# A change to a kernel

A Trainium2 kernel in Tile for eight cores. Each change is traced through the code before it is run; then its result is given, and at the end why.

## The inputs

From the reference program:

~~~python
kernel_name = 'mk_xattn_seq_d1_seqx_r4_661fa9'
~~~

The reference program's inputs, by name, type and shape, before any split over the cores:

~~~text
x: bfloat16 [32, 256, 256]
ctx_768: bfloat16 [32, 256, 192]
L0_xattn_Wq1: bfloat16 [256, 1024]
L0_xattn_Wk1: bfloat16 [256, 1024]
L0_xattn_Wv1: bfloat16 [256, 1024]
L0_xattn_Wo1: bfloat16 [1024, 256]
L0_xattn_bo1: bfloat16 [256]
L0_xattn_Wq2: bfloat16 [256, 1024]
L0_xattn_Wk2: bfloat16 [192, 1024]
L0_xattn_Wv2: bfloat16 [192, 1024]
L0_xattn_Wo2: bfloat16 [1024, 256]
L0_xattn_bo2: bfloat16 [256]
L0_xattn_Wp: bfloat16 [256, 2048]
L0_xattn_bp: bfloat16 [2048]
L0_xattn_W2: bfloat16 [1024, 256]
L0_xattn_b2: bfloat16 [256]
L0_xattn_g1: bfloat16 [256]
L0_xattn_be1: bfloat16 [256]
L0_xattn_g2: bfloat16 [256]
L0_xattn_be2: bfloat16 [256]
L0_xattn_g3: bfloat16 [256]
L0_xattn_be3: bfloat16 [256]
~~~

## The kernel

This version passes the check below.

~~~python
import concourse.bass as bass
from concourse import mybir
from concourse.masks import make_identity
ACT = mybir.ActivationFunctionType
ALU = mybir.AluOpType
F32 = mybir.dt.float32
BF = mybir.dt.bfloat16
NB = 4
H = 16
EPS = 1e-5
P = "L0_xattn_"
def input_shard_spec():
    c = ("core_a", "core_b", "hbm")
    return {"x": (c, None, None), "ctx_768": (c, None, None)}
def kernel(tc, ins, outs):
    nc = tc.nc
    out = outs[0]
    pe, act, dve, pool, sp = nc.tensor, nc.scalar, nc.vector, nc.gpsimd, nc.sync
    with (
        tc.sbuf_pool(name="const", bufs=1) as cp,
        tc.sbuf_pool(name="work", bufs=2) as wp,
        tc.sbuf_pool(name="att", bufs=2) as ap_,
        tc.psum_pool(name="ps", bufs=1) as ps,
    ):
        x_sb = cp.tile([128, NB, 2, 256], BF, name="x_sb")
        c_sb = cp.tile([128, NB, 2, 192], BF, name="c_sb")
        for b in range(NB):
            sp.dma_start(out=x_sb[:, b], in_=ins["x"][b].rearrange("(t p) d -> p t d", p=128))
        def wload(name, eng, kp=128):
            w = ins[P + name]
            K, N = w.shape
            t = cp.tile([kp, K // kp, N], BF, name="w_" + name)
            eng.dma_start(out=t[:], in_=w[:, :].rearrange("(k p) n -> p k n", p=kp))
            return t
        def colload(name, n):
            t0 = cp.tile([128, n], BF, name="cb_" + name)
            with nc.allow_non_contiguous_dma(reason="tiny column vectors"):
                pool.dma_start(out=t0[:], in_=ins[P + name][:].rearrange("(k p) -> p k", p=128))
            t = cp.tile([128, n], F32, name="cf_" + name)
            pool.tensor_copy(t[:], t0[:])
            return t
        def rowload(name):
            t = cp.tile([128, 256], BF, name="rb_" + name)
            pool.dma_start(out=t[:], in_=ins[P + name][:].partition_broadcast(128))
            return t
        ident = cp.tile([128, 128], BF, name="ident")
        make_identity(nc, ident[:])
        mhalf = cp.tile([128, 1], F32, name="mhalf")
        dve.memset(mhalf[:], -0.5)
        g1, be1 = colload("g1", 2), colload("be1", 2)
        Wq1 = wload("Wq1", act)
        Wk1 = wload("Wk1", sp)
        Wv1 = wload("Wv1", act)
        for b in range(NB):
            sp.dma_start(out=c_sb[:, b], in_=ins["ctx_768"][b].rearrange("(t p) d -> p t d", p=128))
        bo1 = rowload("bo1")
        Wk2 = wload("Wk2", sp, 96)
        Wv2 = wload("Wv2", sp, 96)
        Wo1 = wload("Wo1", sp)
        Wq2 = wload("Wq2", sp)
        g2, be2 = colload("g2", 2), colload("be2", 2)
        bo2 = rowload("bo2")
        Wo2 = wload("Wo2", sp)
        Wp = wload("Wp", sp)
        W2 = wload("W2", sp)
        g3, be3 = colload("g3", 2), colload("be3", 2)
        bp = colload("bp", 16)
        b2 = rowload("b2")
        def big(dt=F32):
            n = 1024 if dt == F32 else 2048
            return ps.tile([128, n], dt, name="big", tag="big", bufs=3)
        def layernorm_T(src, g, be, hT, col0):
            pt = big(BF)
            for t in range(2):
                st = wp.tile([128, 6], F32, name="st", bufs=4)
                dve.bn_stats(st[:], src[:, t])
                mv = wp.tile([128, 2], F32, name="mv", bufs=4)
                dve.bn_aggr(mv[:], st[:])
                rs = wp.tile([128, 1], F32, name="rs", bufs=4)
                ve = wp.tile([128, 1], F32, name="ve", bufs=4)
                pool.tensor_scalar_add(ve[:], mv[:, 1:2], EPS)
                pool.tensor_tensor(rs[:], ve[:], mhalf[:], ALU.pow)
                h = wp.tile([128, 256], BF, name="h", bufs=4)
                pool.tensor_scalar(h[:], src[:, t], mv[:, 0:1], rs[:], ALU.subtract, ALU.mult)
                for k in range(2):
                    pe.transpose(pt[:, k * 256 + t * 128:k * 256 + t * 128 + 128], h[:, k * 128:(k + 1) * 128], ident[:])
            for k in range(2):
                dve.tensor_scalar(hT[:, k, col0:col0 + 256], pt[:, k * 256:(k + 1) * 256],
                                  g[:, k:k + 1], be[:, k:k + 1], ALU.mult, ALU.add)
        def projT(W, rhs, nk, dst, evac):
            for half in range(2):
                pt = big()
                for m in range(4):
                    mm = half * 4 + m
                    for k in range(nk):
                        pe.matmul(pt[:, m * 256:(m + 1) * 256], W[:, k, mm * 128:(mm + 1) * 128], rhs[:, k],
                                  start=(k == 0), stop=(k == nk - 1))
                evac(dst[:, half * 4:half * 4 + 4].rearrange("p a b -> p (a b)"), pt[:])
        def projV(W, lhs, nk, dst, evac):
            for t in range(2):
                pt = big()
                for half in range(2):
                    for k in range(nk):
                        pe.matmul(pt[:, half * 512:(half + 1) * 512], lhs[:, k, t * 128:(t + 1) * 128],
                                  W[:, k, half * 512:(half + 1) * 512], start=(k == 0), stop=(k == nk - 1))
                evac(dst[:, t, :, 0:64], pt[:].rearrange("p (h d) -> p h d", d=64))
        def attention(qT, kT, V, Wo, resid, dst):
            oT = ap_.tile([128, 8, 256], BF, name="oT")
            for grp in ((0, 1, 2), (3, 4, 5), (6, 7)):
                pv = [ps.tile([128, 512], F32, name="pv", tag="pv", bufs=2) for _ in range(2)]
                n = 2 * len(grp)
                for gi, p in enumerate(grp):
                    S = big()
                    S4 = S[:].rearrange("p (h k q) -> p h k q", h=2, k=2)
                    for kt in range(2):
                        for h in range(2):
                            pe.matmul(S4[:, h, kt], kT[64 * h:64 * h + 64, p, kt * 128:(kt + 1) * 128],
                                      qT[64 * h:64 * h + 64, p], start=True, stop=True)
                    E = ap_.tile([128, 2, 2, 256], BF, name="E", bufs=4)
                    act.activation(E[:].rearrange("p h k q -> p (h k q)"), S[:], ACT.Exp, scale=0.125)
                    for qt in range(2):
                        for h in range(2):
                            c0 = (2 * gi + h) * 65
                            for kt in range(2):
                                pe.matmul(pv[qt][:, c0:c0 + 65], E[:, h, kt, qt * 128:(qt + 1) * 128],
                                          V[:, kt, 2 * p + h], start=(kt == 0), stop=(kt == 1))
                o = ap_.tile([128, 2, 384], BF, name="o", bufs=3)
                for qt in range(2):
                    v3 = pv[qt][:, 0:n * 65].rearrange("p (h d) -> p h d", d=65)
                    rc = wp.tile([128, 8], F32, name="rc", bufs=4)
                    dve.reciprocal(rc[:, 0:n], v3[:, :, 64])
                    dve.tensor_tensor(o[:, qt, 0:n * 64].rearrange("p (h d) -> p h d", d=64), v3[:, :, 0:64],
                                      rc[:, 0:n].unsqueeze(2).broadcast_to([128, n, 64]), ALU.mult)
                pt = big(BF)
                for gi in range(len(grp)):
                    for qt in range(2):
                        c0 = gi * 256 + qt * 128
                        pe.transpose(pt[:, c0:c0 + 128], o[:, qt, gi * 128:(gi + 1) * 128], ident[:])
                dve.tensor_copy(oT[:, grp[0]:grp[0] + len(grp)].rearrange("p a b -> p (a b)"), pt[:, 0:n * 128])
            pt = big()
            for qt in range(2):
                for c in range(8):
                    pe.matmul(pt[:, qt * 256:(qt + 1) * 256], oT[:, c, qt * 128:(qt + 1) * 128], Wo[:, c],
                              start=(c == 0), stop=(c == 7))
            dve.tensor_tensor(dst.rearrange("p a b -> p (a b)"), pt[:, 0:512], resid.rearrange("p a b -> p (a b)"), ALU.add)
        def ev_a(o, i):
            act.copy(o, i)
        def ev_v(o, i):
            dve.tensor_copy(o, i)
        x2b = cp.tile([128, NB, 2, 256], F32, name="x2b")
        h3T = cp.tile([128, 2, NB * 256], BF, name="h3T")
        for b in range(NB):
            hT = wp.tile([128, 2, 256], BF, name="hT")
            layernorm_T(x_sb[:, b], g1, be1, hT, 0)
            qT = ap_.tile([128, 8, 256], BF, name="qT")
            kT = ap_.tile([128, 8, 256], BF, name="kT")
            V = ap_.tile([128, 2, H, 65], BF, name="V")
            pool.memset(V[:, :, :, 64:65], 1.0)
            projT(Wq1, hT, 2, qT, ev_v)
            projT(Wk1, hT, 2, kT, ev_v)
            projV(Wv1, hT, 2, V, ev_v)
            xb = wp.tile([128, 2, 256], F32, name="xb")
            pool.tensor_tensor(xb[:], x_sb[:, b], bo1[:].unsqueeze(1).broadcast_to([128, 2, 256]), ALU.add)
            x1 = wp.tile([128, 2, 256], F32, name="x1")
            attention(qT, kT, V, Wo1, xb[:], x1[:])
            cT = wp.tile([96, 2, 256], BF, name="cT")
            pt = big(BF)
            for t in range(2):
                for k in range(2):
                    c0 = k * 256 + t * 128
                    pe.transpose(pt[0:96, c0:c0 + 128], c_sb[:, b, t, k * 96:(k + 1) * 96], ident[:])
            dve.tensor_copy(cT[:].rearrange("p a b -> p (a b)"), pt[0:96, 0:512])
            kT2 = ap_.tile([128, 8, 256], BF, name="kT2")
            V2 = ap_.tile([128, 2, H, 65], BF, name="V2")
            pool.memset(V2[:, :, :, 64:65], 1.0)
            projT(Wk2, cT, 2, kT2, ev_v)
            projV(Wv2, cT, 2, V2, ev_v)
            h2T = wp.tile([128, 2, 256], BF, name="h2T")
            layernorm_T(x1[:], g2, be2, h2T, 0)
            qT2 = ap_.tile([128, 8, 256], BF, name="qT2")
            projT(Wq2, h2T, 2, qT2, ev_v)
            x1b = wp.tile([128, 2, 256], F32, name="x1b")
            pool.tensor_tensor(x1b[:], x1[:], bo2[:].unsqueeze(1).broadcast_to([128, 2, 256]), ALU.add)
            x2 = wp.tile([128, 2, 256], F32, name="x2")
            attention(qT2, kT2, V2, Wo2, x1b[:], x2[:])
            layernorm_T(x2[:], g3, be3, h3T, b * 256)
            pool.tensor_tensor(x2b[:, b], x2[:], b2[:].unsqueeze(1).broadcast_to([128, 2, 256]), ALU.add)
        mine = cp.tile([128, NB, 2, 256], BF, name="mine")
        every = cp.tile([128, 8, NB * 512], BF, name="every")
        for g in range(2):
            rhs = [h3T[:, k, g * 512:(g + 1) * 512] for k in range(2)]
            fT = ap_.tile([128, 8, 512], BF, name="fT", bufs=1)
            for m in range(8):
                pt = big()
                for half in range(2):
                    mm = m + 8 * half
                    for k in range(2):
                        pe.matmul(pt[:, half * 512:(half + 1) * 512], Wp[:, k, mm * 128:(mm + 1) * 128], rhs[k],
                                  start=(k == 0), stop=(k == 1))
                ge = wp.tile([128, 512], BF, name="ge", bufs=3)
                act.activation(ge[:], pt[:, 512:1024], ACT.Gelu, bias=bp[:, 8 + m:9 + m])
                dve.scalar_tensor_tensor(fT[:, m], pt[:, 0:512], bp[:, m:m + 1], ge[:], ALU.add, ALU.mult)
            for bb in range(2):
                b = 2 * g + bb
                pt = big()
                for t in range(2):
                    for c in range(8):
                        pe.matmul(pt[:, t * 256:(t + 1) * 256], fT[:, c, bb * 256 + t * 128:bb * 256 + t * 128 + 128], W2[:, c],
                                  start=(c == 0), stop=(c == 7))
                dve.tensor_tensor(mine[:, b].rearrange("p a b -> p (a b)"), pt[:, 0:512],
                                  x2b[:, b].rearrange("p a b -> p (a b)"), ALU.add)
        with tc.collective(replica_groups=[list(range(8))], shared_outs=[every[:]], sems=1) as cc:
            (recv,) = cc.sems
            cc.remote_dma_broadcast_einops(every[:], mine[:].rearrange("p b t d -> p (b t d)"), remote_sem=recv,
                                           repeat="R p f -> S p R f")
            cc.wait_inc(recv, 16, acquire=[every[:]])
        e5 = every[:].rearrange("p r (b t d) -> p r b t d", b=NB, t=2)
        for r in range(8):
            for b in range(NB):
                eng = (sp, act)[b % 2]
                eng.dma_start(out=out[4 * r + b].rearrange("(t p) d -> p t d", p=128), in_=e5[:, r, b])
~~~

## The check

Each version is built for the chip and then run in the instruction-level simulator with its race detector on. The run must end, and the outputs must be finite and agree with the reference within bounds. A version can fail by a data race, a semaphore race, a deadlock, NaN or inf, wrong values, a read of memory that it has not written, or a refusal by the build. The simulator fills memory that was never written with NaN and refuses most reads of bytes that still belong to an earlier tile. Tile gives a tile its slot at its first write; tiles of one tag take their slots in the order in which the code first writes them, while other ready work may be reordered; a deadlock over slots is found when the kernel is built.

## Change 1, to the kernel above

~~~diff
--- before.py
+++ after.py
@@ -1,5 +1,6 @@
 import concourse.bass as bass
 from concourse import mybir
+from concourse.libnrt import PhysicalAddress, get_dma_mask_from_physical, logical_to_physical_core_id
 from concourse.masks import make_identity
 ACT = mybir.ActivationFunctionType
 ALU = mybir.AluOpType
@@ -9,6 +10,7 @@
 H = 16
 EPS = 1e-5
 P = "L0_xattn_"
+GROUPS = ((0, 1, 2), (3, 4, 5), (6, 7))
 def input_shard_spec():
     c = ("core_a", "core_b", "hbm")
     return {"x": (c, None, None), "ctx_768": (c, None, None)}
@@ -20,202 +22,445 @@
         tc.sbuf_pool(name="const", bufs=1) as cp,
         tc.sbuf_pool(name="work", bufs=2) as wp,
         tc.sbuf_pool(name="att", bufs=2) as ap_,
-        tc.psum_pool(name="ps", bufs=1) as ps,
     ):
-        x_sb = cp.tile([128, NB, 2, 256], BF, name="x_sb")
-        c_sb = cp.tile([128, NB, 2, 192], BF, name="c_sb")
-        for b in range(NB):
-            sp.dma_start(out=x_sb[:, b], in_=ins["x"][b].rearrange("(t p) d -> p t d", p=128))
-        def wload(name, eng, kp=128):
-            w = ins[P + name]
-            K, N = w.shape
-            t = cp.tile([kp, K // kp, N], BF, name="w_" + name)
-            eng.dma_start(out=t[:], in_=w[:, :].rearrange("(k p) n -> p k n", p=kp))
-            return t
-        def colload(name, n):
-            t0 = cp.tile([128, n], BF, name="cb_" + name)
-            with nc.allow_non_contiguous_dma(reason="tiny column vectors"):
-                pool.dma_start(out=t0[:], in_=ins[P + name][:].rearrange("(k p) -> p k", p=128))
-            t = cp.tile([128, n], F32, name="cf_" + name)
-            pool.tensor_copy(t[:], t0[:])
-            return t
-        def rowload(name):
-            t = cp.tile([128, 256], BF, name="rb_" + name)
-            pool.dma_start(out=t[:], in_=ins[P + name][:].partition_broadcast(128))
-            return t
-        ident = cp.tile([128, 128], BF, name="ident")
-        make_identity(nc, ident[:])
-        mhalf = cp.tile([128, 1], F32, name="mhalf")
-        dve.memset(mhalf[:], -0.5)
-        g1, be1 = colload("g1", 2), colload("be1", 2)
-        Wq1 = wload("Wq1", act)
-        Wk1 = wload("Wk1", sp)
-        Wv1 = wload("Wv1", act)
-        for b in range(NB):
-            sp.dma_start(out=c_sb[:, b], in_=ins["ctx_768"][b].rearrange("(t p) d -> p t d", p=128))
-        bo1 = rowload("bo1")
-        Wk2 = wload("Wk2", sp, 96)
-        Wv2 = wload("Wv2", sp, 96)
-        Wo1 = wload("Wo1", sp)
-        Wq2 = wload("Wq2", sp)
-        g2, be2 = colload("g2", 2), colload("be2", 2)
-        bo2 = rowload("bo2")
-        Wo2 = wload("Wo2", sp)
-        Wp = wload("Wp", sp)
-        W2 = wload("W2", sp)
-        g3, be3 = colload("g3", 2), colload("be3", 2)
-        bp = colload("bp", 16)
-        b2 = rowload("b2")
-        def big(dt=F32):
-            n = 1024 if dt == F32 else 2048
-            return ps.tile([128, n], dt, name="big", tag="big", bufs=3)
-        def layernorm_T(src, g, be, hT, col0):
-            pt = big(BF)
-            for t in range(2):
-                st = wp.tile([128, 6], F32, name="st", bufs=4)
-                dve.bn_stats(st[:], src[:, t])
-                mv = wp.tile([128, 2], F32, name="mv", bufs=4)
-                dve.bn_aggr(mv[:], st[:])
-                rs = wp.tile([128, 1], F32, name="rs", bufs=4)
-                ve = wp.tile([128, 1], F32, name="ve", bufs=4)
-                pool.tensor_scalar_add(ve[:], mv[:, 1:2], EPS)
-                pool.tensor_tensor(rs[:], ve[:], mhalf[:], ALU.pow)
-                h = wp.tile([128, 256], BF, name="h", bufs=4)
-                pool.tensor_scalar(h[:], src[:, t], mv[:, 0:1], rs[:], ALU.subtract, ALU.mult)
-                for k in range(2):
-                    pe.transpose(pt[:, k * 256 + t * 128:k * 256 + t * 128 + 128], h[:, k * 128:(k + 1) * 128], ident[:])
-            for k in range(2):
-                dve.tensor_scalar(hT[:, k, col0:col0 + 256], pt[:, k * 256:(k + 1) * 256],
-                                  g[:, k:k + 1], be[:, k:k + 1], ALU.mult, ALU.add)
-        def projT(W, rhs, nk, dst, evac):
-            for half in range(2):
-                pt = big()
-                for m in range(4):
-                    mm = half * 4 + m
-                    for k in range(nk):
-                        pe.matmul(pt[:, m * 256:(m + 1) * 256], W[:, k, mm * 128:(mm + 1) * 128], rhs[:, k],
-                                  start=(k == 0), stop=(k == nk - 1))
-                evac(dst[:, half * 4:half * 4 + 4].rearrange("p a b -> p (a b)"), pt[:])
-        def projV(W, lhs, nk, dst, evac):
-            for t in range(2):
-                pt = big()
-                for half in range(2):
-                    for k in range(nk):
-                        pe.matmul(pt[:, half * 512:(half + 1) * 512], lhs[:, k, t * 128:(t + 1) * 128],
-                                  W[:, k, half * 512:(half + 1) * 512], start=(k == 0), stop=(k == nk - 1))
-                evac(dst[:, t, :, 0:64], pt[:].rearrange("p (h d) -> p h d", d=64))
-        def attention(qT, kT, V, Wo, resid, dst):
-            oT = ap_.tile([128, 8, 256], BF, name="oT")
-            for grp in ((0, 1, 2), (3, 4, 5), (6, 7)):
-                pv = [ps.tile([128, 512], F32, name="pv", tag="pv", bufs=2) for _ in range(2)]
-                n = 2 * len(grp)
-                for gi, p in enumerate(grp):
-                    S = big()
-                    S4 = S[:].rearrange("p (h k q) -> p h k q", h=2, k=2)
-                    for kt in range(2):
-                        for h in range(2):
-                            pe.matmul(S4[:, h, kt], kT[64 * h:64 * h + 64, p, kt * 128:(kt + 1) * 128],
-                                      qT[64 * h:64 * h + 64, p], start=True, stop=True)
-                    E = ap_.tile([128, 2, 2, 256], BF, name="E", bufs=4)
-                    act.activation(E[:].rearrange("p h k q -> p (h k q)"), S[:], ACT.Exp, scale=0.125)
+        psum = {}
+        with tc.block(name="main", schedule_with_timeline_sim=True):
+            everyone = [list(range(8))]
+            every = cp.tile([128, 8, NB, 512], BF, name="every")
+            counts = cp.tile([128, 8], F32, name="counts")
+            x_sb = cp.tile([128, NB, 2, 256], BF, name="x_sb")
+            c_sb = cp.tile([128, NB, 2, 192], BF, name="c_sb")
+            mine = x_sb
+            def xload(b):
+                sp.dma_start(out=x_sb[:, b], in_=ins["x"][b].rearrange("(t p) d -> p t d", p=128))
+            def cload(b):
+                sp.dma_start(out=c_sb[:, b], in_=ins["ctx_768"][b].rearrange("(t p) d -> p t d", p=128))
+            def wload(name, eng, kp=128, split=1):
+                w = ins[P + name]
+                K, N = w.shape
+                t = cp.tile([kp, K // kp, N], BF, name="w_" + name)
+                n = N // split
+                for s in range(split):
+                    eng.dma_start(out=t[:, :, s * n:(s + 1) * n],
+                                  in_=w[:, s * n:(s + 1) * n].rearrange("(k p) n -> p k n", p=kp))
+                return t
+            def colload(name, n, eng):
+                t0 = cp.tile([128, n], BF, name="cb_" + name)
+                with nc.allow_non_contiguous_dma(reason="tiny column vectors"):
+                    eng.dma_start(out=t0[:], in_=ins[P + name][:].rearrange("(k p) -> p k", p=128))
+                t = cp.tile([128, n], F32, name="cf_" + name)
+                pool.tensor_copy(t[:], t0[:])
+                return t
+            def rowload(name, eng):
+                t = cp.tile([128, 256], BF, name="rb_" + name)
+                eng.dma_start(out=t[:], in_=ins[P + name][:].partition_broadcast(128))
+                return t
+            xload(0)
+            g1, be1 = colload("g1", 2, act), colload("be1", 2, act)
+            ident = cp.tile([128, 128], BF, name="ident")
+            make_identity(nc, ident[:])
+            mhalf = cp.tile([128, 2], F32, name="mhalf")
+            dve.memset(mhalf[:], -0.5)
+            Wq1 = wload("Wq1", act)
+            Wk1 = wload("Wk1", sp)
+            Wv1 = wload("Wv1", act)
+            xload(1)
+            cload(0)
+            Wk2 = wload("Wk2", sp, 96)
+            Wv2 = wload("Wv2", sp, 96)
+            Wo1 = wload("Wo1", sp)
+            bo1 = rowload("bo1", sp)
+            g2, be2 = colload("g2", 2, sp), colload("be2", 2, sp)
+            Wq2 = wload("Wq2", sp)
+            xload(2)
+            cload(1)
+            bo2 = rowload("bo2", sp)
+            Wo2 = wload("Wo2", sp)
+            g3, be3 = colload("g3", 2, sp), colload("be3", 2, sp)
+            xload(3)
+            cload(2)
+            cload(3)
+            Wp = wload("Wp", sp)
+            W2 = wload("W2", sp)
+            bp = colload("bp", 16, sp)
+            b2 = rowload("b2", sp)
+            x1s = {}
+            xb = cp.tile([128, NB, 2, 256], F32, name="xb")
+            x2b = xb
+            h3T = cp.tile([128, 2, NB * 256], BF, name="h3T")
+            att_in, oTs = {}, {}
+            rcs = cp.tile([128, NB, 2, 8, 4], F32, name="rcs")
+            def evac(o, i, who):
+                if who == "a":
+                    act.copy(o, i)
+                else:
+                    dve.tensor_copy(o, i)
+            with tc.psum_pool(name="ps", bufs=1) as ps, tc.manual_schedule(engines={mybir.EngineType.PE}):
+                def fill(dt=F32):
+                    return psum["fill"](dt)
+                psum["fill"] = lambda dt: ps.tile([128, 512 if dt == F32 else 1024], dt, name="f", tag="f", bufs=4)
+                def ln_stats(src):
+                    mv = wp.tile([128, 2, 2], F32, name="mv", bufs=4)
+                    for t in range(2):
+                        st = wp.tile([128, 6], F32, name="st", bufs=4)
+                        dve.bn_stats(st[:], src[:, t])
+                        dve.bn_aggr(mv[:, t], st[:])
+                    ve = wp.tile([128, 2], F32, name="ve", bufs=4)
+                    rs = wp.tile([128, 2], F32, name="rs", bufs=4)
+                    pool.tensor_scalar_add(ve[:], mv[:, :, 1], EPS)
+                    pool.tensor_tensor(rs[:], ve[:], mhalf[:], ALU.pow)
+                    h = wp.tile([128, 2, 256], BF, name="h", bufs=4)
+                    for t in range(2):
+                        dve.tensor_scalar(h[:, t], src[:, t], mv[:, t, 0:1], rs[:, t:t + 1], ALU.subtract, ALU.mult)
+                    return h
+                def ln_T(h, g, be, hT, col0):
+                    pt = fill(BF)
+                    for k in range(2):
+                        for t in range(2):
+                            c0 = k * 256 + t * 128
+                            pe.transpose(pt[:, c0:c0 + 128], h[:, t, k * 128:(k + 1) * 128], ident[:])
+                    for k in range(2):
+                        dve.tensor_scalar(hT[:, k, col0:col0 + 256], pt[:, k * 256:(k + 1) * 256],
+                                          g[:, k:k + 1], be[:, k:k + 1], ALU.mult, ALU.add)
+                def projT(W, rhs, dst):
+                    def one(j, who):
+                        pt = fill()
+                        for m in range(2):
+                            mm = 2 * j + m
+                            for k in range(2):
+                                pe.matmul(pt[:, m * 256:(m + 1) * 256], W[:, k, mm * 128:(mm + 1) * 128], rhs[:, k],
+                                          start=(k == 0), stop=(k == 1))
+                        evac(dst[:, 2 * j:2 * j + 2].rearrange("p a b -> p (a b)"), pt[:], who)
+                    return [(0.525, lambda who, j=j: one(j, who)) for j in range(4)]
+                def projV(W, lhs, dst):
+                    def one(t, half, who):
+                        pt = fill()
+                        for k in range(2):
+                            pe.matmul(pt[:], lhs[:, k, t * 128:(t + 1) * 128], W[:, k, half * 512:(half + 1) * 512],
+                                      start=(k == 0), stop=(k == 1))
+                        evac(dst[:, t, half * 8:half * 8 + 8, 0:64], pt[:].rearrange("p (h d) -> p h d", d=64), who)
+                    return [(0.525, lambda who, t=t, half=half: one(t, half, who)) for half in range(2) for t in range(2)]
+                def newV(name):
+                    V = ap_.tile([128, 2, H, 65], BF, name=name)
+                    pool.memset(V[:, :, :, 64:65], 1.0)
+                    return V
+                def stA(b):
+                    h = ln_stats(x_sb[:, b])
+                    pool.tensor_tensor(xb[:, b, 0], x_sb[:, b, 0], bo1[:], ALU.add)
+                    pool.tensor_tensor(xb[:, b, 1], x_sb[:, b, 1], bo1[:], ALU.add)
+                    hT = wp.tile([128, 2, 256], BF, name="hT")
+                    qT = ap_.tile([128, 8, 256], BF, name="qT")
+                    kT = ap_.tile([128, 8, 256], BF, name="kT")
+                    V = newV("V")
+                    att_in[b, 1] = (qT, kT, V)
+                    qs, ks, vs = projT(Wq1, hT, qT), projT(Wk1, hT, kT), projV(Wv1, hT, V)
+                    return [(0.26, lambda who: ln_T(h, g1, be1, hT, 0))] + qs + ks + vs
+                def stKV2(b):
+                    cT = wp.tile([96, 2, 256], BF, name="cT")
+                    qT = ap_.tile([128, 8, 256], BF, name="qT2")
+                    kT = ap_.tile([128, 8, 256], BF, name="kT2")
+                    V = newV("V2")
+                    att_in[b, 2] = (qT, kT, V)
+                    def ct(who):
+                        pt = fill(BF)
+                        for t in range(2):
+                            for k in range(2):
+                                c0 = k * 256 + t * 128
+                                pe.transpose(pt[0:96, c0:c0 + 128], c_sb[:, b, t, k * 96:(k + 1) * 96], ident[:])
+                        evac(cT[:].rearrange("p a b -> p (a b)"), pt[0:96, 0:512], "v")
+                    return [(0.26, ct)] + projT(Wk2, cT, kT) + projV(Wv2, cT, V)
+                def oproj(oT, Wo, qt, resid, dst):
+                    pt = fill()
+                    for c in range(8):
+                        pe.matmul(pt[:, 0:256], oT[:, c, qt * 128:(qt + 1) * 128], Wo[:, c], start=(c == 0), stop=(c == 7))
+                    dve.tensor_tensor(dst[:, qt], pt[:, 0:256], resid[:, qt], ALU.add)
+                def stO1(b):
+                    x1 = wp.tile([128, 2, 256], F32, name="x1", bufs=3)
+                    hs = {}
+                    def o(qt):
+                        oproj(oTs[b, 1], Wo1, qt, xb[:, b], x1)
+                        if qt == 1:
+                            hs["h"] = ln_stats(x1)
+                            x1b = wp.tile([128, 2, 256], F32, name="x1b", bufs=3)
+                            for t in range(2):
+                                pool.tensor_tensor(x1b[:, t], x1[:, t], bo2[:], ALU.add)
+                            x1s[b] = x1b
+                    return [(1.05, lambda who: o(0)), (1.05, lambda who: o(1))], hs
+                def stQ2(b, hs):
+                    h2T = wp.tile([128, 2, 256], BF, name="h2T")
+                    return [(0.26, lambda who: ln_T(hs["h"], g2, be2, h2T, 0))] + projT(Wq2, h2T, att_in[b, 2][0])
+                def stO2(b):
+                    x2 = wp.tile([128, 2, 256], F32, name="x2")
+                    hs = {}
+                    def o(qt):
+                        oproj(oTs[b, 2], Wo2, qt, x1s[b], x2)
+                        if qt == 1:
+                            hs["h"] = ln_stats(x2)
+                            for t in range(2):
+                                pool.tensor_tensor(x2b[:, b, t], x2[:, t], b2[:], ALU.add)
+                    return ([(1.05, lambda who: o(0)), (1.05, lambda who: o(1))],
+                            [(0.26, lambda who: ln_T(hs["h"], g3, be3, h3T, b * 256))])
+                def du_S(b, layer, j):
+                    qT, kT, V = att_in[b, layer]
+                    Es = []
+                    Ss = [ps.tile([128, 2, 2, 256], F32, name="s", tag="s", bufs=2) for _ in range(2)]
+                    for i, S in enumerate(Ss):
+                        p = 2 * j + i
+                        for kt in range(2):
+                            for h in range(2):
+                                pe.matmul(S[:, h, kt], kT[64 * h:64 * h + 64, p, kt * 128:(kt + 1) * 128],
+                                          qT[64 * h:64 * h + 64, p], start=True, stop=True)
+                    for S in Ss:
+                        E = ap_.tile([128, 2, 2, 256], BF, name="E", bufs=4)
+                        act.activation(E[:].rearrange("p h k q -> p (h k q)"), S[:].rearrange("p h k q -> p (h k q)"),
+                                       ACT.Exp, scale=0.125)
+                        Es.append(E)
+                    return Es
+                def du_PV(b, layer, p, E):
+                    V = att_in[b, layer][2]
+                    pv = ps.tile([128, 512], F32, name="pv", tag="f", bufs=4)
                     for qt in range(2):
                         for h in range(2):
-                            c0 = (2 * gi + h) * 65
+                            c0 = (2 * qt + h) * 65
                             for kt in range(2):
-                                pe.matmul(pv[qt][:, c0:c0 + 65], E[:, h, kt, qt * 128:(qt + 1) * 128],
-                                          V[:, kt, 2 * p + h], start=(kt == 0), stop=(kt == 1))
-                o = ap_.tile([128, 2, 384], BF, name="o", bufs=3)
-                for qt in range(2):
-                    v3 = pv[qt][:, 0:n * 65].rearrange("p (h d) -> p h d", d=65)
-                    rc = wp.tile([128, 8], F32, name="rc", bufs=4)
-                    dve.reciprocal(rc[:, 0:n], v3[:, :, 64])
-                    dve.tensor_tensor(o[:, qt, 0:n * 64].rearrange("p (h d) -> p h d", d=64), v3[:, :, 0:64],
-                                      rc[:, 0:n].unsqueeze(2).broadcast_to([128, n, 64]), ALU.mult)
-                pt = big(BF)
-                for gi in range(len(grp)):
+                                pe.matmul(pv[:, c0:c0 + 65], E[:, h, kt, qt * 128:(qt + 1) * 128], V[:, kt, 2 * p + h],
+                                          start=(kt == 0), stop=(kt == 1))
+                    v3 = pv[:, 0:260].rearrange("p (a d) -> p a d", d=65)
+                    rc = rcs[:, b, layer - 1, p]
+                    dve.reciprocal(rc, v3[:, :, 64])
+                    o = ap_.tile([128, 2, 128], BF, name="o", bufs=4)
+                    dve.tensor_tensor(o[:].rearrange("p q (h d) -> p (q h) d", d=64), v3[:, :, 0:64],
+                                      rc.unsqueeze(2).broadcast_to([128, 4, 64]), ALU.mult)
+                    return pv, o
+                def du_T(b, layer, p, pv, o):
+                    tt = pv[:, 384:512].bitcast(BF)
                     for qt in range(2):
-                        c0 = gi * 256 + qt * 128
-                        pe.transpose(pt[:, c0:c0 + 128], o[:, qt, gi * 128:(gi + 1) * 128], ident[:])
-                dve.tensor_copy(oT[:, grp[0]:grp[0] + len(grp)].rearrange("p a b -> p (a b)"), pt[:, 0:n * 128])
-            pt = big()
-            for qt in range(2):
-                for c in range(8):
-                    pe.matmul(pt[:, qt * 256:(qt + 1) * 256], oT[:, c, qt * 128:(qt + 1) * 128], Wo[:, c],
-                              start=(c == 0), stop=(c == 7))
-            dve.tensor_tensor(dst.rearrange("p a b -> p (a b)"), pt[:, 0:512], resid.rearrange("p a b -> p (a b)"), ALU.add)
-        def ev_a(o, i):
-            act.copy(o, i)
-        def ev_v(o, i):
-            dve.tensor_copy(o, i)
-        x2b = cp.tile([128, NB, 2, 256], F32, name="x2b")
-        h3T = cp.tile([128, 2, NB * 256], BF, name="h3T")
-        for b in range(NB):
-            hT = wp.tile([128, 2, 256], BF, name="hT")
-            layernorm_T(x_sb[:, b], g1, be1, hT, 0)
+                        pe.transpose(tt[:, qt * 128:(qt + 1) * 128], o[:, qt], ident[:])
+                    dve.tensor_copy(oTs[b, layer][:, p], tt)
+                fillq = []
+                turn = [0]
+                def take(budget, who):
+                    i = 0
+                    while fillq and budget > 0.2:
+                        c, f = fillq.pop(0)
+                        f(who[min(i, len(who) - 1)])
+                        budget -= c
+                        i += 1
+                pend = {}
+                def finish_T():
+                    if "T" in pend:
+                        for args in pend.pop("T"):
+                            du_T(*args)
+                def du(b, layer, j, fills):
+                    fillq.extend(fills)
+                    per = sum(c for c, _ in fillq)
+                    Es = du_S(b, layer, j) if b is not None else None
+                    finish_T()
+                    prev = pend.pop("E", None)
+                    take(per * 0.25, "v")
+                    Ts = []
+                    if prev:
+                        pb, pl, pj, pE = prev
+                        Ts.append((pb, pl, 2 * pj, *du_PV(pb, pl, 2 * pj, pE[0])))
+                        take(per * 0.25, "a")
+                        Ts.append((pb, pl, 2 * pj + 1, *du_PV(pb, pl, 2 * pj + 1, pE[1])))
+                    take(100, "av")
+                    if Ts:
+                        pend["T"] = Ts
+                    if Es:
+                        pend["E"] = (b, layer, j, Es)
+                def slot(b, layer, *fills):
+                    if b is not None:
+                        oTs[b, layer] = ap_.tile([128, 8, 256], BF, name="oT", bufs=3)
+                    for j, f in enumerate(fills):
+                        du(b, layer, j, f)
+                for i, (c, f) in enumerate(stA(0)):
+                    f("av"[i % 2])
+                a1, kv0 = stA(1), stKV2(0)
+                slot(0, 1, a1[:5], a1[5:9], a1[9:13], kv0[:5])
+                a2 = stA(2)
+                (o, hs), kv1 = stO1(0), stKV2(1)
+                q = stQ2(0, hs)
+                slot(1, 1, kv0[5:9], o, a2[:5], q[:3] + a2[5:7])
+                o, hs = stO1(1)
+                slot(0, 2, q[3:] + a2[7:9], o, a2[9:13], kv1[:5])
+                (p, l), a3 = stO2(0), stA(3)
+                q = stQ2(1, hs)
+                slot(2, 1, kv1[5:9], p, q, a3[:4] + l)
+                (o, hs), kv2 = stO1(2), stKV2(2)
+                slot(1, 2, a3[4:9], o, a3[9:13], kv2[:5])
+                p, l = stO2(1)
+                q = stQ2(2, hs)
+                kv3 = stKV2(3)
+                slot(3, 1, kv2[5:9], q, p, kv3[:5] + l)
+                o, hs = stO1(3)
+                q = stQ2(3, hs)
+                slot(2, 2, kv3[5:7], o, kv3[7:9], q[:3])
+                p, l = stO2(2)
+                slot(3, 2, q[3:], p, [], l)
+                slot(None, 0, [], [])
+                p, l = stO2(3)
+                for c, f in p:
+                    f("v")
+                last_ln = l
+            ok = wp.tile([128, 512], BF, name="ge", bufs=3)[:, 0:256]
+            cnt = wp.tile([128, 1], F32, name="cnt", bufs=1)
+            ones = cp.tile([128, 1], F32, name="ones")
+            flag = wp.tile([1, 1], mybir.dt.int32, name="flag", bufs=1)
+            rflat = rcs[:].rearrange("p a b c d -> p (a b c d)")
+            pool.memset(ones[:], 1.0)
+            dve.tensor_scalar(ok, rflat, 1e-20, None, ALU.is_ge)
+            dve.scalar_tensor_tensor(ok, rflat, 1e20, ok, ALU.is_le, ALU.mult, accum_out=cnt[:])
+            with tc.psum_pool(name="ps2", bufs=1, reuse_waits="tile") as ps:
+                psum["ps"] = ps
+                psum["fill"] = lambda dt: psum["ps"].tile([128, 512 if dt == F32 else 1024], dt, name="py", tag="py", bufs=2)
+                def geglu(g):
+                    rhs = [h3T[:, k, g * 512:(g + 1) * 512] for k in range(2)]
+                    fT = ap_.tile([128, 8, 512], BF, name="fT", bufs=1)
+                    for m in range(8):
+                        pg = psum["ps"].tile([128, 512], F32, name="pg", bufs=3)
+                        pa = psum["ps"].tile([128, 512], F32, name="pa", bufs=3)
+                        for half, pt in ((1, pg), (0, pa)):
+                            mm = m + 8 * half
+                            for k in range(2):
+                                pe.matmul(pt[:], Wp[:, k, mm * 128:(mm + 1) * 128], rhs[k], start=(k == 0), stop=(k == 1))
+                        ge = wp.tile([128, 512], BF, name="ge", bufs=3)
+                        act.activation(ge[:], pg[:], ACT.Gelu, bias=bp[:, 8 + m:9 + m])
+                        dve.scalar_tensor_tensor(fT[:, m], pa[:], bp[:, m:m + 1], ge[:], ALU.add, ALU.mult)
+                    return fT
+                def down(b, fT):
+                    pt = psum["ps"].tile([128, 512], F32, name="py", bufs=2)
+                    for t in range(2):
+                        for c in range(8):
+                            pe.matmul(pt[:, t * 256:(t + 1) * 256],
+                                      fT[:, c, (b % 2) * 256 + t * 128:(b % 2) * 256 + t * 128 + 128], W2[:, c],
+                                      start=(c == 0), stop=(c == 7))
+                    dve.tensor_tensor(mine[:, b].rearrange("p a b -> p (a b)"), pt[:],
+                                      x2b[:, b].rearrange("p a b -> p (a b)"), ALU.add)
+                def group(g):
+                    fT = geglu(g)
+                    down(2 * g, fT)
+                    down(2 * g + 1, fT)
+                with tc.collective(replica_groups=everyone, shared_outs=[counts[:]], sems=1) as c1:
+                    c1.remote_dma_broadcast_einops(counts[:].unsqueeze(2), cnt[:], remote_sem=c1.sems[0], repeat="R p f -> S p R f")
+                    c1.wait_inc(c1.sems[0], 16, acquire=[counts[:]])
+                    group(0)
+                    for c, f in last_ln:
+                        f("v")
+                    group(1)
+                    pf = psum["ps"].tile([128, 512], F32, name="py", bufs=2)
+                    total = wp.tile([1, 1], F32, name="total", bufs=1)
+                    pe.matmul(pf[0:1, 0:8], ones[:], counts[:], start=True, stop=True)
+                    dve.reduce_sum(total[:], pf[0:1, 0:8], axis=mybir.AxisListType.X)
+                    dve.tensor_copy(flag[:], total[:])
+        def store(first):
+            o4 = out.rearrange("(r b) (t p) d -> b t p r d", b=NB, p=128)
+            for b in range(NB):
+                for t in range(2):
+                    if first:
+                        sp.dma_start(out=o4[b, t][:, 0], in_=mine[:, b, t])
+                    sp.dma_start(out=o4[b, t][:, first:],
+                                 in_=every[:, first:, b, t * 256:(t + 1) * 256])
+        def gather(cc):
+            for arm in tc.SwitchCoreId([mybir.EngineType.Pool]):
+                r = arm.logical % 8
+                first = arm.logical - r
+                to = PhysicalAddress.from_phys(logical_to_physical_core_id(first, arm.node_id_4), node_id=arm.node_id_4)
+                for b in range(NB):
+                    if r:
+                        cc.remote_dma(every[:, r, b], mine[:, b].rearrange("p t d -> p (t d)"),
+                                      remote_sem=cc.sems[b], pid=to.pnc, routing_id=to.rid,
+                                      dma_engine_mask=get_dma_mask_from_physical(arm.pa.phys, to.phys))
+                    else:
+                        arrivals = sum(
+                            get_dma_mask_from_physical(logical_to_physical_core_id(first + q, arm.node_id_4), to.phys).bit_count()
+                            for q in range(1, 8))
+                        if b == 0:
+                            cc.wait_entry_barrier(synchronizes=[every[:]])
+                        cc.wait_inc(cc.sems[b], arrivals, acquire=[every[:, 1:, b]])
+        def safe_attention(hq, kvT, Wq, Wk, Wv, V):
             qT = ap_.tile([128, 8, 256], BF, name="qT")
             kT = ap_.tile([128, 8, 256], BF, name="kT")
-            V = ap_.tile([128, 2, H, 65], BF, name="V")
-            pool.memset(V[:, :, :, 64:65], 1.0)
-            projT(Wq1, hT, 2, qT, ev_v)
-            projT(Wk1, hT, 2, kT, ev_v)
-            projV(Wv1, hT, 2, V, ev_v)
-            xb = wp.tile([128, 2, 256], F32, name="xb")
-            pool.tensor_tensor(xb[:], x_sb[:, b], bo1[:].unsqueeze(1).broadcast_to([128, 2, 256]), ALU.add)
-            x1 = wp.tile([128, 2, 256], F32, name="x1")
-            attention(qT, kT, V, Wo1, xb[:], x1[:])
+            for c, f in projT(Wq, hq, qT) + projT(Wk, kvT, kT) + projV(Wv, kvT, V):
+                f("v")
+            oT = ap_.tile([128, 8, 256], BF, name="oT", bufs=3)
+            for p in range(8):
+                for qt in range(2):
+                    o = ap_.tile([128, 2, 128], BF, name="o", bufs=4)
+                    for h in range(2):
+                        r = slice(64 * h, 64 * h + 64)
+                        S = psum["ps"].tile([128, 512], F32, name="pa", bufs=3)
+                        pe.matmul(S[:, 0:256], qT[r, p, qt * 128:(qt + 1) * 128], kT[r, p], start=True, stop=True)
+                        nm = wp.tile([128, 2], F32, name="nm", bufs=2)
+                        dve.reduce_max(nm[:, 0:1], S[:, 0:256], axis=mybir.AxisListType.X)
+                        dve.tensor_scalar(nm[:, 1:2], nm[:, 0:1], -0.125, None, ALU.mult)
+                        E = ap_.tile([128, 2, 2, 256], BF, name="E", bufs=4)
+                        e, eT = E[:, 0, 0], E[:, 0, 1]
+                        act.activation(e, S[:, 0:256], ACT.Exp, scale=0.125, bias=nm[:, 1:2])
+                        pt = fill(BF)
+                        for kt in range(2):
+                            pe.transpose(pt[:, kt * 128:(kt + 1) * 128], e[:, kt * 128:(kt + 1) * 128], ident[:])
+                        dve.tensor_copy(eT, pt[:, 0:256])
+                        pv = psum["ps"].tile([128, 512], F32, name="pg", bufs=3)
+                        for kt in range(2):
+                            pe.matmul(pv[:, 0:65], eT[:, kt * 128:(kt + 1) * 128], V[:, kt, 2 * p + h],
+                                      start=(kt == 0), stop=(kt == 1))
+                        rc = wp.tile([128, 2], F32, name="rc", bufs=2)
+                        dve.reciprocal(rc[:, 0:1], pv[:, 64:65])
+                        dve.tensor_scalar(o[:, 0, 64 * h:64 * h + 64], pv[:, 0:64], rc[:, 0:1], None, ALU.mult)
+                    pt = fill(BF)
+                    pe.transpose(pt[:, 0:128], o[:, 0], ident[:])
+                    dve.tensor_copy(oT[:, p, qt * 128:(qt + 1) * 128], pt[:, 0:128])
+            return oT
+        def safe_batch(b):
+            xf = wp.tile([128, 2, 256], BF, name="h", bufs=4)
+            cf = wp.tile([128, 2, 256], BF, name="h", bufs=4)
+            sp.dma_start(out=xf[:], in_=ins["x"][bass.ds(b, 1)].rearrange("o (t p) d -> p (o t) d", p=128))
+            sp.dma_start(out=cf[:, :, 0:192], in_=ins["ctx_768"][bass.ds(b, 1)].rearrange("o (t p) d -> p (o t) d", p=128))
+            hT = wp.tile([128, 2, 256], BF, name="hT")
+            ln_T(ln_stats(xf), g1, be1, hT, 0)
+            oT = safe_attention(hT, hT, Wq1, Wk1, Wv1, newV("V"))
+            x1 = wp.tile([128, 2, 256], F32, name="x1", bufs=3)
+            xr = wp.tile([128, 2, 256], F32, name="x1b", bufs=3)
+            for t in range(2):
+                dve.tensor_tensor(xr[:, t], xf[:, t], bo1[:], ALU.add)
+                oproj(oT, Wo1, t, xr, x1)
+            hT = wp.tile([128, 2, 256], BF, name="hT")
+            ln_T(ln_stats(x1), g2, be2, hT, 0)
             cT = wp.tile([96, 2, 256], BF, name="cT")
-            pt = big(BF)
+            pt = fill(BF)
             for t in range(2):
                 for k in range(2):
                     c0 = k * 256 + t * 128
-                    pe.transpose(pt[0:96, c0:c0 + 128], c_sb[:, b, t, k * 96:(k + 1) * 96], ident[:])
+                    pe.transpose(pt[0:96, c0:c0 + 128], cf[:, t, k * 96:(k + 1) * 96], ident[:])
             dve.tensor_copy(cT[:].rearrange("p a b -> p (a b)"), pt[0:96, 0:512])
-            kT2 = ap_.tile([128, 8, 256], BF, name="kT2")
-            V2 = ap_.tile([128, 2, H, 65], BF, name="V2")
-            pool.memset(V2[:, :, :, 64:65], 1.0)
-            projT(Wk2, cT, 2, kT2, ev_v)
-            projV(Wv2, cT, 2, V2, ev_v)
-            h2T = wp.tile([128, 2, 256], BF, name="h2T")
-            layernorm_T(x1[:], g2, be2, h2T, 0)
-            qT2 = ap_.tile([128, 8, 256], BF, name="qT2")
-            projT(Wq2, h2T, 2, qT2, ev_v)
-            x1b = wp.tile([128, 2, 256], F32, name="x1b")
-            pool.tensor_tensor(x1b[:], x1[:], bo2[:].unsqueeze(1).broadcast_to([128, 2, 256]), ALU.add)
+            oT = safe_attention(hT, cT, Wq2, Wk2, Wv2, newV("V"))
             x2 = wp.tile([128, 2, 256], F32, name="x2")
-            attention(qT2, kT2, V2, Wo2, x1b[:], x2[:])
-            layernorm_T(x2[:], g3, be3, h3T, b * 256)
-            pool.tensor_tensor(x2b[:, b], x2[:], b2[:].unsqueeze(1).broadcast_to([128, 2, 256]), ALU.add)
-        mine = cp.tile([128, NB, 2, 256], BF, name="mine")
-        every = cp.tile([128, 8, NB * 512], BF, name="every")
-        for g in range(2):
-            rhs = [h3T[:, k, g * 512:(g + 1) * 512] for k in range(2)]
-            fT = ap_.tile([128, 8, 512], BF, name="fT", bufs=1)
-            for m in range(8):
-                pt = big()
-                for half in range(2):
-                    mm = m + 8 * half
-                    for k in range(2):
-                        pe.matmul(pt[:, half * 512:(half + 1) * 512], Wp[:, k, mm * 128:(mm + 1) * 128], rhs[k],
-                                  start=(k == 0), stop=(k == 1))
-                ge = wp.tile([128, 512], BF, name="ge", bufs=3)
-                act.activation(ge[:], pt[:, 512:1024], ACT.Gelu, bias=bp[:, 8 + m:9 + m])
-                dve.scalar_tensor_tensor(fT[:, m], pt[:, 0:512], bp[:, m:m + 1], ge[:], ALU.add, ALU.mult)
-            for bb in range(2):
-                b = 2 * g + bb
-                pt = big()
-                for t in range(2):
-                    for c in range(8):
-                        pe.matmul(pt[:, t * 256:(t + 1) * 256], fT[:, c, bb * 256 + t * 128:bb * 256 + t * 128 + 128], W2[:, c],
-                                  start=(c == 0), stop=(c == 7))
-                dve.tensor_tensor(mine[:, b].rearrange("p a b -> p (a b)"), pt[:, 0:512],
-                                  x2b[:, b].rearrange("p a b -> p (a b)"), ALU.add)
-        with tc.collective(replica_groups=[list(range(8))], shared_outs=[every[:]], sems=1) as cc:
-            (recv,) = cc.sems
-            cc.remote_dma_broadcast_einops(every[:], mine[:].rearrange("p b t d -> p (b t d)"), remote_sem=recv,
-                                           repeat="R p f -> S p R f")
-            cc.wait_inc(recv, 16, acquire=[every[:]])
-        e5 = every[:].rearrange("p r (b t d) -> p r b t d", b=NB, t=2)
-        for r in range(8):
-            for b in range(NB):
-                eng = (sp, act)[b % 2]
-                eng.dma_start(out=out[4 * r + b].rearrange("(t p) d -> p t d", p=128), in_=e5[:, r, b])
+            xr = wp.tile([128, 2, 256], F32, name="x1b", bufs=3)
+            for t in range(2):
+                dve.tensor_tensor(xr[:, t], x1[:, t], bo2[:], ALU.add)
+                oproj(oT, Wo2, t, xr, x2)
+            hT = wp.tile([128, 2, 256], BF, name="hT")
+            ln_T(ln_stats(x2), g3, be3, hT, 0)
+            dve.tensor_copy(h3T[:, :, bass.ds(b * 256, 256)], hT[:])
+            xr = wp.tile([128, 2, 256], F32, name="x1b", bufs=3)
+            for t in range(2):
+                dve.tensor_tensor(xr[:, t], x2[:, t], b2[:], ALU.add)
+            dve.tensor_copy(x2b[:, bass.ds(b, 1)].rearrange("p o a b -> p (o a) b"), xr[:])
+        with tc.collective(replica_groups=everyone, shared_outs=[every[:]], sems=4) as cc:
+            gather(cc)
+        store(1)
+        good = nc.values_load(flag[0:1, 0:1], min_val=0, max_val=262144,
+                              skip_runtime_bounds_check_because="a count of at most 262144 table entries")
+        with tc.If(good != 262144), tc.psum_pool(name="ps3", bufs=1) as ps:
+            psum["ps"] = ps
+            with tc.For_i(0, NB, 1) as b:
+                safe_batch(b)
+            group(0)
+            group(1)
+            with tc.collective(replica_groups=everyone, shared_outs=[every[:]], sems=1) as c2:
+                inc = c2.remote_dma_broadcast_einops(
+                    every[:].rearrange("p r b f -> p r (b f)"), mine[:].rearrange("p b t d -> p (b t d)"),
+                    remote_sem=c2.sems[0], repeat="R p f -> S p R f")
+                c2.wait_inc(c2.sems[0], inc, acquire=[every[:]])
+            store(0)
~~~

### Trace

1. The hunks in order.
 - Imports: core-address helpers.
 - `GROUPS`: defined, then unused.
 - Pools: the outer `ps` pool goes; `ps`, `ps2` and `ps3` come one after another. `every` becomes `[128, 8, NB, 512]`, `mine = x_sb`, `x2b = xb`, and `counts` is new.
 - Loads: same weights, in a new order and partly on new queues.
 - Attention: cut into `du_S`, `du_PV`, `du_T` with fills between; PE is in `manual_schedule`; tags `f` (4) and `s` (2).
 - Check: `ok`, `cnt`, `flag`, and a broadcast of `counts`.
 - GEGLU: tags `pg` (3), `pa` (3), `py` (2).
 - `gather`: per-core arms, four semaphores; `store(1)`.
 - Fallback: `tc.If(good != 262144)`, safe path, broadcast, `store(0)`.

2. PSUM. In `ps`, an `f` tile of 512 F32 or 1024 BF is 2 KiB, so 4 banks; an `s` tile is 2·2·256·4 = 4 KiB, twice, so 4 more. Total 8. In `ps2`, 3+3+2 = 8. In `ps3` the safe path uses `pa`, `pg`, `py` with the same counts, again 8. Every matmul output is at most 512 F32. All three fit.

3. SBUF.
 - Const: `every` 32768, `x_sb` 4096, `c_sb` 3072, six projection weights 24576, `Wo1`+`Wo2` 8192, `Wp` 8192, `W2` 4096, `xb` 8192, `h3T` 4096, `rcs` 1024, rows 1536, the rest 468: 100308 in all.
 - Att: four q/k names ×2 32768, `V` and `V2` 16640, `E` 8192, `o` 2048, `oT` 12288, `fT` 8192: 80128.
 - Work: `h` 4096, `hT`, `h2T`, `cT` 6144, `x1` and `x1b` 12288, `x2` 4096, `ge` 3072, small ones 268: 29964.
 - The sum is 210400 bytes. The Trainium skill's SBUF page puts the usable size near 208 KiB. The margin is about 2,400 bytes; rounding about thirty tiny tiles up to 32 bytes costs about 1 KiB. It fits, narrowly.

4. Can fixed PE order deadlock on tag `f`? In one `du`, PE runs S, then the old `du_T`, fills, PV 0, fills, PV 1, fills. Both PV tiles stay live until the next `du`'s `finish_T`, so two slots are pinned. Fills use the other two, and each is released by its evacuation without later PE work. Slots come from a free pool, so a fill need not take a pinned slot. At the next `du`, S uses tag `s`, whose tiles are freed by Exp. Exp needs an `E` slot: two `E` are held by the pending PV and two more exist. No cycle.

5. Is each stage's data ready on PE? First trip: `slot(0, 1, ...)` follows all of `stA(0)`. Middle: `slot(0, 2)` at j=0 needs qT2 chunks 0 and 1; `q[:3]` ran in `slot(1, 1)`'s last unit and gave chunks 0–3, while `q[3:]` runs in unit 0, before j=2. `stO1(0)` sits in unit 1 of `slot(1, 1)`: unit 0 does the last PV of (0,1), and `finish_T` opens unit 1 ahead of the fills. Last: two empty units drain (3,2), then `stO2(3)`; `last_ln` runs between `group(0)` and `group(1)`, and only `group(1)` reads columns 512 onward. The order holds.

6. Ring reuse. qT of batch 2 is first written in unit 2 of `slot(1, 1)`; qT of batch 0 had its last S in `slot(0, 1)`. V of batch 2 is memset on Pool early, pending V(0)'s last PV in unit 0 of `slot(1, 1)`; Pool is not in the manual set, so other ready work may go round it. `oT` has 3 slots: (2,1) reuses (0,1), consumed in `slot(1, 1)`. `x1b` of batch 3 reuses batch 0's, read in `slot(2, 1)`. All closed.

7. Aliases. `mine[:, b]` overwrites `x_sb[:, b]` after `xb` and the statistics have read it; same tile, so tracked. `x2b[:, b, t]` is written after `oproj` reads `xb[:, b]`, since it needs `x2`, which needs `x1`. The fallback reloads x from `ins`, so the overwritten `x_sb` is harmless.

8. `du_T` writes BF transposes at `pv[:, 384:512]`, the bank whose columns 0–259 hold PV. The Trainium skill's PSUM page says such a transpose clears the bank's written-bits without touching other data. PV accumulation is over by then, and the transposes need `o`, which is DVE's last read of PV. Closed. Writes start at word boundaries with even runs.

9. Check count. `rcs` has 4·2·8·4 = 256 entries per partition, all written by `du_PV`. `accum_out` gives 256 per partition, ×128×8 = 262144, exact in F32 and equal to the test. `counts` is waited with 16, as in the original broadcast form. `flag` is identical on all cores, so the branch agrees everywhere.

10. `gather`. Core r≠0 sends `every[:, r, b]` to the first core on `sems[b]`; only r=0 waits, for the summed mask bit counts, with one semaphore per b. The DMA page of the skill says each participating engine posts its own increment, which matches counting mask bits. Different b cannot fill each other's count. No semaphore race is visible.

11. Then `store(1)` runs on every core: `in_=every[:, first:, b, ...]`. On core 0 slots 1–7 are acquired and slot 0 comes from `mine`. Question: what do cores 1–7 read? Nothing lands in their `every` before the fallback, so they copy unwritten bytes to their own `out`, and put their own `mine` in slot 0. If every core's output were compared, that would give NaN. The printed lines do not say which core's `out` is compared; both the one-root gather and the slot-0 shortcut make sense only if core 0's is. This stays open and is the main risk.

12. Fallback. It is traced even when not taken. `safe_batch` releases `h` slots before the fifth use (`h` of the first norm is done), and has three `x1b` for three slots. `nm`, `rc` and `E` are written before being read. Its broadcast waits for `inc` as returned. Nothing refused on sight.

13. Weighing: schedule, banks, slots and counts close. The riskiest new access is the read of `every[:, 1:]` in `store(1)`, closed on core 0 by `cc.wait_inc(cc.sems[b], arrivals, acquire=[every[:, 1:, b]])` and unclosed on the other cores. The forecast is a pass, with NaN or an unwritten read on cores 1–7 as the likeliest failure.

Verdict before the run: it passes the check (chance of passing: 64 in 100).

### Result

The version read memory that it had not written, or went out of bounds.

~~~text
concourse.bass_interp.WorkerFailure: Worker process crashed during simulation: 2 (exit code 1), 3 (exit code 1), 4 (exit code 1), 5 (exit code 1), 6 (exit code 1)
Worker 2 raised RuntimeError: Attempt to read data for sbuf tensor every_104 (id: 6) accessed memory that's uninitialized
(The other workers' errors are in this exception's `raised`, and on stderr.)
~~~

## Trying a fix

Step 11 found it: `every_104` is `every`, and worker 2, like the listed 3–6, likely a core that receives nothing, reaches `store(1)`. Each core's full `out` needs every slot landed locally, so here `gather` delivers per batch to all cores; `store(0)` then mends the misplaced slot 0.

~~~diff
--- before.py
+++ after.py
@@ -363,20 +363,9 @@
                                  in_=every[:, first:, b, t * 256:(t + 1) * 256])
         def gather(cc):
-            for arm in tc.SwitchCoreId([mybir.EngineType.Pool]):
-                r = arm.logical % 8
-                first = arm.logical - r
-                to = PhysicalAddress.from_phys(logical_to_physical_core_id(first, arm.node_id_4), node_id=arm.node_id_4)
-                for b in range(NB):
-                    if r:
-                        cc.remote_dma(every[:, r, b], mine[:, b].rearrange("p t d -> p (t d)"),
-                                      remote_sem=cc.sems[b], pid=to.pnc, routing_id=to.rid,
-                                      dma_engine_mask=get_dma_mask_from_physical(arm.pa.phys, to.phys))
-                    else:
-                        arrivals = sum(
-                            get_dma_mask_from_physical(logical_to_physical_core_id(first + q, arm.node_id_4), to.phys).bit_count()
-                            for q in range(1, 8))
-                        if b == 0:
-                            cc.wait_entry_barrier(synchronizes=[every[:]])
-                        cc.wait_inc(cc.sems[b], arrivals, acquire=[every[:, 1:, b]])
+            for b in range(NB):
+                cc.remote_dma_broadcast_einops(every[:, :, b], mine[:, b].rearrange("p t d -> p (t d)"),
+                                               remote_sem=cc.sems[b], repeat="R p f -> S p R f")
+            for b in range(NB):
+                cc.wait_inc(cc.sems[b], 16, acquire=[every[:, :, b]])
         def safe_attention(hq, kvT, Wq, Wk, Wv, V):
             qT = ap_.tile([128, 8, 256], BF, name="qT")
@@ -450,5 +439,5 @@
         with tc.collective(replica_groups=everyone, shared_outs=[every[:]], sems=4) as cc:
             gather(cc)
-        store(1)
+        store(0)
         good = nc.values_load(flag[0:1, 0:1], min_val=0, max_val=262144,
                               skip_runtime_bounds_check_because="a count of at most 262144 table entries")
~~~

Each of the eight cores adds 2 to each receiver's semaphore for batch b, so 16 covers all eight slots before the stores read them. The four semaphores keep batches apart, and no SBUF space is added. The new risk is the strided destination `every[:, :, b]`, whose batches interleave, and four broadcasts in one collective. A fault after the first store may also have been hidden. The known broadcast form outweighs these. Chance of passing: 72 in 100.

The patched version passed the check.

The pass confirms that stores from slots landed on each core clear the unwritten read; it does not prove the first try's "Each core's full `out` needs every slot landed locally", since no printed line says which `out` is compared. The patched version, not run on a chip, cures the fault for the check. It gives up the one-root gather and the slot 0 shortcut. Storing only in the receiving core's arm is another place to mend, untested.

## Why change 1 failed

The rule comes from the check: a store's read of memory that the version has not written fails on any core, compared or not. Before the change, `cc.remote_dma_broadcast_einops(every[:], ...)` pushed all eight slots to each core, and `acquire=[every[:]]` held the stores until they had landed. A sender's arm in `gather` has no such delivery. The join pads its count up to the largest, so its stores get past that count although no data arrives.

On a chip. Only the checker objects to this; by the code and the pages no harm to the result on a chip follows (not run).

The trace in hindsight. Step 11 found the read but made the outcome depend on which core's `out` is compared, and step 13 then forecast a pass. The check's refusal of unwritten reads needs no compared output, so the step's own finding already decided the case as a failure.

Step 10's "only r=0 waits" is false: `wait_inc` holds later accesses of the acquired slices, and after the join a sender's stores wait too, for a count that the join itself pads up. The patched version has no arms in `gather`, so that padding is gone.

To carry over. When an all-core broadcast becomes a gather to one core, check each later read of the receive buffer on the cores that only send: the simulator refuses a store's unwritten read there even if that core's output is never compared.
